# A change to a kernel

A Trainium2 kernel in raw Bass. Each change is traced through the code before it is run; then its result is given, and at the end why.

## The inputs

From the reference program:

~~~python
kernel_name = 'mk_xattn_seq_d1_seqx_r4_994c63'
~~~

The reference program's inputs, by name, type and shape:

~~~text
x: float32 [4, 1024, 256]
ctx_1024: float32 [4, 154, 256]
L0_xattn_W_qkv: float32 [256, 768]
L0_xattn_W_self_out: float32 [256, 256]
L0_xattn_W_q: float32 [256, 256]
L0_xattn_W_kv: float32 [256, 512]
L0_xattn_W_cross_out: float32 [256, 256]
L0_xattn_W1: float32 [256, 1024]
L0_xattn_b1: float32 [1024]
L0_xattn_W2: float32 [1024, 256]
L0_xattn_b2: float32 [256]
L0_xattn_ln1_scale: float32 [256]
L0_xattn_ln1_bias: float32 [256]
L0_xattn_ln2_scale: float32 [256]
L0_xattn_ln2_bias: float32 [256]
L0_xattn_ln3_scale: float32 [256]
L0_xattn_ln3_bias: float32 [256]
~~~

## The kernel

This version passes the check below. Parts that the changes do not touch are left out, as marked.

~~~python
from contextlib import ExitStack
import concourse.bass as bass
from concourse import mybir
ALU = mybir.AluOpType
ACT = mybir.ActivationFunctionType
AX = mybir.AxisListType
F32 = mybir.dt.float32
BF16 = mybir.dt.bfloat16
F32R = mybir.dt.float32r
P = 128
EPS = 1e-6
MASKED = -1e30
# ... lines 13 to 16 left out
):
    B, L, D = x.shape
    LX = ctx_in.shape[1]
# ... lines 20 to 22 left out
    KC = D // P
    FC = F // P
    HF = 512
# ... lines 26 to 47 left out
    with ExitStack() as ctx:
# ... lines 49 to 82 left out
        cT = vst_mem[:, 0:2 * KC * HF].rearrange("p (h k t) -> p h k t", h=2, k=KC)
# ... lines 84 to 112 left out
        cT_hi, cT_lo = sb("cT_hi", [P, 2, KC, HF], F32R), sb("cT_lo", [P, 2, KC, HF], F32R)
# ... lines 114 to 159 left out
        c_hi, c_lo, nxT_high, nxT_low = sem("c_hi"), sem("c_lo"), sem("nxT_high"), sem("nxT_low")
# ... lines 161 to 164 left out
        class Attention:
            def __init__(self, n, causal, nk, nkb, qp, kp_dram, v_dram, out_dram, s_banks, acc, m_banks,
# ... lines 167 to 178 left out
                self.NS = len(self.steps)
# ... lines 180 to 191 left out
                self.last = [max(s for s in range(self.NS) if self.steps[s][0] == hf) for hf in range(2)]
                self.diag = [s for s in range(self.NS) if causal and P * self.steps[s][1] >= HF * self.steps[s][0]]
# ... lines 194 to 197 left out
                self.m_free = sem(f"{n}_m_free")
                if causal:
                    self.mxc_ready = sem(f"{n}_mxc_ready")
                    self.exp_seen = sem(f"{n}_exp_seen")
                    self.mask_done = sem(f"{n}_mask_done")
                self.nm_hi = sem(f"{n}_nm_hi")
                self.rows_in = [sem(f"{n}_rows_in{i}") for i in range(2)]
                self.st_ready = sem(f"{n}_st_ready")
                self.exp_done = sem(f"{n}_exp_done")
                self.pv_done = sem(f"{n}_pv_done")
                self.acc_free = sem(f"{n}_acc_free")
                self.rs_done = sem(f"{n}_rs_done")
                self.oN_done = sem(f"{n}_oN_done")
                self.oC_ready = [sem(f"{n}_oC_ready{i}") for i in range(2)]
                self.oC_stored = [sem(f"{n}_oC_stored{i}") for i in range(2)]
            def tile_use(self, v, n):
                if isinstance(v, int) and v == 0:
                    return n
                return (self.MT + 1) * v + n - (n < self.M0)
            def turn_use(self, v):
                return (self.MT + 1) * (v + 1) - 1 + self.M0 * (v < 4 * B - 1)
        SA = Attention("S", True, L, L // P, q_parts, k_parts, v_aug, self_ctx, [0, 1, 2], [3], [(4, 5), (6, 7)],
                       units_at=(1, 7, 7, 13, 13, 17, 21, 23, 28, 30, 34, 34, 38, 38, 44, 45, 47, 49, 52, 54), turn_at=2,
                       weigh_at=(4, 0, 1, 1, 2, 1, 1, 1, 1, 1, 0, 2),
                       sums_at=(8, 1), invert_at=(10, 3), back_at=(14, 14), divide_at=(5, 4))
        XA = Attention("X", False, LX, 2, qx_parts, kx_parts, vx_aug, cross_ctx, [0, 1, 4], [5], [(2, 3), (6, 7)],
                       units_at=(0, 8, 9, 11, 15, 17), turn_at=4, weigh_at=(1, 0, 3, 2),
                       sums_at=(5, 1), invert_at=(5, 2), back_at=(6, 5), divide_at=(3, 1))
        EARLY_UNITS, EARLY_SLOTS, EARLY_FROM = 2, 12, 20
        n_slots = 6 * EARLY_SLOTS - EARLY_FROM
# ... lines 228 to 234 stand in the diff
            for i in range(n_slots_x)]
        def units_before_x(n):
            units = [u for slot in early_slots_x[:max(0, EARLY_SLOTS_X * (n - 2 * (B - 2)))] for u in slot]
            return len(units) + ((1, XA.M0 - 1) in units)
        PROJECT_AT = (1, 2)
        LAG = 2
        TAIL = LAG + 1
        PROBS_STEPS = NPT // 4
        def order_heads(copy, dst, src, c, done):
            for k in range(KC):
                for j in range(2):
                    copy(ordered(dst, k, c, j), heads(src, k, c, j)).then_inc(done, 1)
        def ordered(w, k, c, j):
            return w[:, k, P * c:P * c + P].rearrange("p (g j d a) -> p j g d a", g=2, j=2, d=DK)[:, j]
        def heads(w, k, c, j):
            return w[:, k, P * c:P * c + P].rearrange("p (a j g d) -> p j g d a", g=2, j=2, d=DK)[:, j]
        def keys_of(a, v):
            width = a.nkb * P
            at = 0 if a.causal else width * (v // 4)
            return k_st[v % 4][:, :, at:at + width]
        def unit_banks(a, use, ring):
            x, y = a.m_banks[use % ring]
            return bank[:, x:y + 1, :]
        def fill_stacks(eng, w, filled):
            eng.memset(q_st[w][:, :, :].rearrange("p i t -> p (i t)").bitcast(F32), 0.0).then_inc(filled, 1)
            eng.memset(k_st[w][:, :, :].rearrange("p i t -> p (i t)").bitcast(F32), 1.0).then_inc(filled, 1)
        def sequence(eng, a, slot):
            for q in range(4 * B * a.NS + max(TAIL, a.divide_at[1] + 1)):
                slot(q, 0)
        block = ctx.enter_context(nc.Block())
        @block.sync
        def _(sp):
# ... lines 267 to 289 left out
            def store_a(b, more, ahead, then=None):
                for hf in range(2):
                    for s in range(4):
                        if then and s == 2:
                            then(hf)
# ... lines 295 to 301 left out
                    if ahead:
                        sp.wait_ge(A.nx_ready, 2 * b + 2 + hf + 1)
                        load_x(A, x, b + 2, hf)
                if more:
# ... lines 306 to 349 left out
            def first_stacks(hf):
                if hf == 0:
# ... lines 352 to 354 left out
                    load_stacks(SA, 0, 0)
            def second_stacks(hf):
                if hf == 0:
                    sp.wait_ge(st_filled, 2)
                    load_stacks(SA, 1, 0)
            def third_stacks(hf):
                if hf == 0:
                    rows(SA, 0, 0)
                    sp.wait_ge(st_filled, 4)
                    load_stacks(SA, 2, 0)
                else:
                    load_values(SA, 1, 0)
# ... lines 367 to 369 left out
            for s in range(8):
                sp.wait_ge(A.parts_stored[s], 16 + 16 * B)
            for s in range(2):
                sp.wait_ge(v_stored[s], 16 + 16 * B)
                sp.wait_ge(px_stored[s], 16 + 16 * B)
            sp.wait_ge(vx_stored, 16 + 16 * B)
            def attention(a, then, ahead):
                def store(v0, b):
                    u = v0 // 2 + 2 * b
                    for hf in range(2):
                        sp.wait_ge(a.oC_ready[hf], 1 + u + 1)
                        sp.dma_start(one(a.out_dram, u).rearrange("u p t -> p (u t)")[:, HF * hf:HF * hf + HF],
                                     oC[:, hf]).then_inc(a.oC_stored[hf], 16)
                def window(v0, b):
                    v = v0 + 4 * b
                    if v0 + 3 < 4 * B and (v0 or a is SA):
                        if v0:
                            sp.wait_ge(a.st_ready, 4 * a.NS * v)
                        else:
                            sp.wait_ge(st_filled, 6)
                        load_stacks(a, v0 + 3, b, "qk" if a.causal else "q")
                    if v0 + 1 < 4 * B:
                        rows(a, v0 + 1, b)
                    if v0 + 3 < 4 * B and v0 % 2 == 0:
                        sp.wait_ge(a.pv_done, PROBS_STEPS + a.NS * v)
                        load_values(a, v0 + 3, b)
                    if v0 and v0 % 2 == 0:
                        store(v0 - 1, b)
                for hf in range(2):
                    sp.sem_inc(a.oC_stored[hf], 16)
# ... lines 400 to 409 stand in the diff
                    sp.wait_ge(a.oC_stored[hf], 16 + 16 * 2 * 2)
                ahead()
                store(4 * B - 1, 0)
            def load_dense(ph, src, cdram, b, hf):
                load_x(ph, src, b, hf)
                sp.dma_start(cT[:, hf], cdram[bass.ds(2 * b, 2)].rearrange("c p t -> p c t")[:, :, HF * hf:HF * hf + HF]
                             ).then_inc(ph.x_in[hf], 16)
            def first_c():
                for hf in range(2):
                    load_dense(C, x, self_ctx, 0, hf)
                for dst, src in ((w1_sb, w1), (w2_sb, w2)):
                    sp.dma_start(dst[:, :, :], src.rearrange("(k p) n -> p k n", p=P)).then_inc(w_ffn, 16)
            for s in range(2):
                sp.sem_inc(x1_stored[s], 16)
            for s in range(4):
                sp.sem_inc(C.parts_stored[s], 16)
            def sums_c(b, hf, more):
                sp.wait_ge(C.xn_done, 2 + 2 * (2 * b + hf) + 2)
                sp.dma_start(tokens(x1_dram, b, hf), xn[:, hf]).then_inc(x1_stored[hf], 16)
                if more:
                    load_dense(C, x, self_ctx, b + 1, hf)
            def ahead_c():
                for hf in range(2):
                    sums_c(0, hf, True)
                sp.wait_ge(k_spare, 2)
                for v in range(2):
                    load_stacks(XA, v, 0, "k")
            attention(SA, first_c, ahead_c)
            def keys_x(v):
                sp.wait_ge(k_spare, v + 1)
                load_stacks(XA, v, 0, "k")
# ... lines 441 to 448 left out
            for hf in range(2):
                sp.wait_ge(SA.oC_stored[hf], 16 + 16 * 2 * B)
# ... lines 451 to 454 left out
            load_stacks(XA, 0, 0, "q")
            sums_c(2, 1, True)
            products_c(1, 1)
            load_stacks(XA, 1, 0, "q")
            for hf in range(2):
# ... lines 460 to 462 left out
                if hf:
                    load_stacks(XA, 2, 0, "q")
            products_c(3, 0)
            rows(XA, 0, 0)
            products_c(3, 1)
            sp.wait_ge(v_spare, 2)
            load_values(XA, 1, 0)
            load_stacks(XA, 3, 0, "q")
# ... lines 471 to 474 left out
            def load_c(b, hf):
                if b == B - 1:
                    for half in range(2):
                        sp.wait_ge(XA.oC_stored[half], 16 + 16 * 2 * B)
                sp.dma_start(cT[:, hf], cross_ctx[bass.ds(2 * b, 2)].rearrange("c p t -> p c t")[:, :, HF * hf:HF * hf + HF]
# ... lines 480 to 486 left out
            attention(XA, first_e, lambda: None)
# ... lines 488 to 508 left out
        def _(pe):
# ... lines 510 to 519 left out
            def product(dst, terms, between=None):
                for j, (a_hi, a_lo, b_hi, b_lo) in enumerate(terms):
                    if between and j:
                        between(j - 1)
# ... lines 524 to 564 left out
            def values_a(b, hf, i, ahead, between):
                if ahead:
                    pe.wait_ge(A.nxT_ready, KC * (2 * b + hf + 1) + i + 1)
                for t in range(2 * i, 2 * i + 2):
# ... lines 569 to 571 left out
                    if t == 2 * i:
                        between(hf, 6 + 4 * i)
                last.then_inc(v_ready, 1)
                between(hf, 7 + 4 * i)
            def dense_a(b, more, early=None):
                def between(hf, j):
                    if early:
                        first_tiles(SA, early[EARLY_SLOTS * hf + j], EARLY_UNITS)
                for hf in range(2):
                    n = 2 * b + hf
                    ahead = hf == 0 or more
                    pe.wait_ge(nxT_low_a, KC * n + KC)
                    for s in range(4):
# ... lines 585 to 590 left out
                        product(bank[:, 2 + s % 2], [(wqk_hi[:, k, P * s:P * s + P], wqk_lo[:, k, P * s:P * s + P],
                                                      nxT_hi[:, hf, k, :], nxT_lo[:, hf, k, :]) for k in range(KC)],
                                lambda _, j=j: between(hf, j)).then_inc(A.p_ready, 1)
                        between(hf, j + 1)
                        if s == 0:
# ... lines 596 to 598 left out
                            if ahead:
                                transposes(A, n + 1, 1 - hf, 0)
                        if s == 2:
                            pe.wait_ge(w_low_a, 2 * KC + KC)
                            values_a(b, hf, 0, ahead, between)
# ... lines 604 to 611 left out
                    values_a(b, hf, 1, ahead, between)
# ... lines 613 to 630 left out
            def attention(a, ahead):
                pe.sem_inc(a.pv_done, PROBS_STEPS)
                def scores(v0, b, s, i):
                    v, w = v0 + 4 * b, v0 % 4
                    hf, kb, lo, n = a.steps[s]
                    m = a.s_banks[(4 * (a.NS * v0 + s) + i) % a.SB]
                    if s == 0 and i == 0:
                        pe.wait_ge(a.rows_in[v0 % 2], 4 * 16 * (v0 // 2 + 2 * b + 1))
                    pe.wait_ge(a.exp_done, 4 * (a.NS * v + s) + i + 1)
                    rows = slice(HALF * (i % 2), HALF * (i % 2) + HALF)
                    pe.matmul(bank[:, m, 0:n], keys_of(a, v0)[rows, i // 2, P * kb:P * kb + P],
                              q_st[w][rows, i // 2, lo:lo + n], start=True, stop=True).then_inc(a.st_ready, 1)
                def weigh(v0, b, s):
# ... lines 644 to 651 left out
                    else:
                        pe.wait_ge(a.exp_done, a.SB + 4 * (a.NS * v + s) + 4)
                    for i in range(4):
                        pt = (4 * (a.NS * v0 + s) + i) % NPT
# ... lines 656 to 660 left out
                def slot(q, b):
                    v0, s = q // a.NS, q % a.NS
                    for i in range(5):
                        if i == a.weigh_at[s] and 0 <= q - LAG < 4 * B * a.NS:
                            weigh((q - LAG) // a.NS, b, (q - LAG) % a.NS)
# ... lines 666 to 672 left out
                    if v0 >= 4 * B - 2:
                        ahead(q - (4 * B - 2) * a.NS)
# ... lines 675 to 678 left out
            def project_c(b, hf, i):
                n = 2 * b + hf
                pe.wait_ge(C.x_in[hf], 32 * b + 32)
                pe.wait_ge(C.xn_done, 2 + 2 * n + i - 1)
                for t in range(2 * i, 2 * i + 2):
                    for k in range(KC):
                        last = pe.matmul(bank[:, 4 + i, D * (t % 2):D * (t % 2) + D], cT[:, hf, k, P * t:P * t + P],
                                         wso_sb[:, k, :], start=(k == 0), stop=(k == KC - 1))
                last.then_inc(C.o_ready, 1)
            def ahead_c(step):
                if step == 3:
                    pe.wait_ge(SA.m_free, (SA.MT + 1) * 4 * B)
                    pe.wait_ge(w_late, 16 * 4)
                if step in (3, 7, 11, 15):
                    project_c(0, step // 8, step // 4 % 2)
            attention(SA, ahead_c)
            def dense_c(b, more, early=None):
                def between(hf, j):
                    units = early[EARLY_SLOTS_X * hf + j] if early else []
                    if units:
                        pe.wait_ge(C.nxT_ready, 4 * b + 2 * hf + 2)
                    first_tiles(XA, units, EARLY_UNITS_X)
                for hf in range(2):
                    n = 2 * b + hf
                    done = units_before_x(n)
                    if done:
                        pe.wait_ge(XA.m_free, done)
                    transposes(C, n, hf, 6)
                    for i in range(2):
                        if more:
                            project_c(b + 1, hf, i)
                        between(hf, i)
                    pe.wait_ge(C.nxT_ready, 2 * n + 2)
# ... lines 712 to 718 stand in the diff
                dense_c(b, True)
            dense_c(B - 2, True, early_slots_x[:2 * EARLY_SLOTS_X])
            dense_c(B - 1, False, early_slots_x[2 * EARLY_SLOTS_X:])
            pe.wait_ge(C.lo_ready, 2 + 2 * 2 * B)
# ... lines 723 to 729 stand in the diff
                                   [(cT_hi[:, hf, k, P * t:P * t + P], cT_lo[:, hf, k, P * t:P * t + P], wco_hi[:, k, :],
# ... lines 731 to 742 stand in the diff
                for hf in range(2):
                    n = 2 * b + hf
                    ahead = hf == 0 or more
                    pe.wait_ge(nxT_low, 2 * n + 2)
                    for f in range(FC):
                        pe.wait_ge(h_evac, 2 + FC * n + f - 1)
                        product(bank[:, f % 2], [(w1_hi[:, k, P * f:P * f + P], w1_lo[:, k, P * f:P * f + P],
                                                  nT_hi[:, hf, k, :], nT_lo[:, hf, k, :]) for k in range(KC)]
                                ).then_inc(h_ready, 1)
                        if f in PROJECT_AT and ahead:
                            pe.wait_ge(XA.acc_free, 2 + 2 * 4 * B)
                            project_e(b + hf, 1 - hf, PROJECT_AT.index(f))
                    pe.wait_ge(w_low, 4)
                    def part_in(f):
                        pe.wait_ge(h_lo, HRING + FC * n + f + 1)
                    for i in range(2):
                        pe.wait_ge(y_done, 2 + 2 * n + i - 1)
                        for t in range(2 * i, 2 * i + 2):
                            if t == 0:
                                part_in(0)
                            last = product(bank[:, 6 + i, D * (t % 2):D * (t % 2) + D],
                                           [(hT_hi[:, f, P * t:P * t + P], hT_lo[:, f, P * t:P * t + P], w2_hi[:, f, :], w2_lo[:, f, :])
                                            for f in range(FC)], (lambda f: part_in(f + 1)) if t == 0 else None)
                        last.then_inc(f_ready, 1)
                        if i == 0 and ahead:
                            transposes(E, n + 1, 1 - hf, 2)
            pe.wait_ge(XA.exp_done, XA.SB + 4 * 4 * B * XA.NS)
            pe.wait_ge(w_low, 3)
            for b in range(B - 1):
                dense_e(b, True)
            dense_e(B - 1, False)
        @block.scalar
        def _(act):
            act.sem_inc(v_evac, 2)
            act.sem_inc(h_evac, 2)
            act.sem_inc(SA.exp_done, SA.SB)
            act.sem_inc(XA.exp_done, XA.SB)
# ... lines 780 to 784 left out
            def high(ph, use, dst, src):
                act.wait_ge(ph.p_ready, use + 1)
                act.copy(dst, src).then_inc(ph.hi_ready, 1)
            def values_a(b, hf, i):
                act.wait_ge(v_ready, 5 * b + 2 * hf + i + 1)
                for t in range(2 * i, 2 * i + 2):
                    last = act.copy(vst[:, hf, t, :, 0:DK],
                                    bank[:, i, D * (t % 2):D * (t % 2) + D].rearrange("p (h d) -> p h d", d=DK))
                last.then_inc(v_evac, 1)
            def tokens_high(n, hf, k):
                act.wait_ge(A.nxT_ready, KC * n + k + 1)
                act.copy(nxT_hi[:, hf, k, :], nxT[:, hf, k, :]).then_inc(nxT_high_a, 1)
            def dense_a(b, more):
                for hf in range(2):
                    n = 2 * b + hf
                    ahead = hf == 0 or more
                    for s in range(4):
                        act.wait_ge(A.parts_stored[4 * hf + s], 16 * b + 16)
                        high(A, 10 * b + 4 * hf + s, parts[:, hf, s, 0, :], bank[:, 2 + s % 2, :])
                        if s == 0 and ahead:
                            scaled(A, 0, n + 1, 1 - hf, 0)
                        if s in (1, 2) and ahead:
# ... lines 807 to 810 left out
                    if hf == 0:
                        act.wait_ge(ctp_ready, b + 1)
                        act.copy(cxT[:, :, :], bank[:, 0, 0:KC * LX].rearrange("p (k t) -> p k t", k=KC)).then_inc(cxT_ready, 1)
                    if hf == 0:
                        act.wait_ge(cxT_ready, b + 1)
                        act.copy(cxT_hi[:, :, :], cxT[:, :, :]).then_inc(cxT_high, 1)
# ... lines 817 to 822 left out
                for kb in range(2):
                    last = act.copy(vstx[:, kb, :, 0:DK], bank[0:KPX, 0, D * kb:D * kb + D].rearrange("p (h d) -> p h d", d=DK))
                last.then_inc(v_evac, 1)
            act.wait_ge(w_qkv_in, 16)
            for c in range(4):
                order_heads(act.copy, wqk_hi, wqkv_sb, c, w_high_a)
            for k in range(KC):
                act.copy(wv_hi[:, k, :], wqkv_sb[:, k, 2 * D:3 * D]).then_inc(w_high_a, 1)
            act.wait_ge(w_in, 16 * 8)
            act.wait_ge(ones_ok, 7)
            scaled(A, 0, 0, 0, 0)
            for k in range(KC):
                tokens_high(0, 0, k)
            for c in range(2):
                order_heads(act.copy, wkx_hi, wkv_sb, c, w_high_a)
            for k in range(KC):
                act.copy(wvx_hi[:, k, :], wkv_sb[:, k, D:2 * D]).then_inc(w_high_a, 1)
            for b in range(B - 1):
                dense_a(b, True)
            dense_a(B - 1, False)
            def attention(a, ahead):
                def slot(q, b):
                    v0, s = q // a.NS, q % a.NS
                    if v0 >= 4 * B:
                        return
                    v = v0 + 4 * b
                    n = a.steps[s][3]
                    step = a.NS * v + s
                    act.wait_ge(a.pv_done, step + 1)
                    if a is SA and q < PROBS_STEPS:
                        for part in range(2):
                            act.wait_ge(A.parts_stored[2 * q + part], 16 + 16 * B)
                    if a is XA and q == 2:
                        act.wait_ge(C.lo_ready, 2 + 2 * 2 * B)
                    if a is XA and q in (2, 3):
                        for c in range(2):
                            act.wait_ge(C.parts_stored[2 * (q - 2) + c], 16 + 16 * B)
                    for i in range(4):
                        act.wait_ge(a.st_ready, 4 * step + i + 1)
# ... lines 862 to 869 stand in the diff
            for b in range(B):
                for hf in range(2):
                    n = 2 * b + hf
                    scaled(C, 1, n, hf, 6)
                    for c in range(2):
                        act.wait_ge(C.parts_stored[2 * hf + c], 16 * b + 16)
                        high(C, 2 * n + c, parts_c[:, hf, c, 0, :], bank[:, c, :])
            def context_high(b, hf):
# ... lines 878 to 886 stand in the diff
                for k in range(KC):
                    act.wait_ge(E.nxT_ready, 2 * n + k + 1)
                    act.copy(nT_hi[:, hf, k, :], nxT[:, hf, k, :]).then_inc(nxT_high, 1)
            def dense_e(b, more):
                for hf in range(2):
                    n = 2 * b + hf
                    for f in range(FC + 1):
                        if f < FC:
                            act.wait_ge(h_ready, FC * n + f + 1)
                            act.wait_ge(h_lo, FC * n + f + 1)
                            act.activation(hT[:, f % HRING, :], bank[:, f % 2, :], ACT.Relu, bias=b1_sb[:, f:f + 1]).then_inc(h_evac, 1)
                        if f:
                            act.wait_ge(h_evac, 2 + FC * n + f)
                            act.copy(hT_hi[:, f - 1, :], hT[:, (f - 1) % HRING, :]).then_inc(h_hi, 1)
                    if more:
# ... lines 902 to 908 stand in the diff
            for b in range(B - 1):
                dense_e(b, True)
            dense_e(B - 1, False)
        @block.vector
        def _(dve):
            fill_stacks(dve, 0, ones_ok)
            dve.memset(vst[:, :, :, :, DK:NV].rearrange("p a t h e -> p (a t h) e"), 1.0).then_inc(ones_ok, 1)
            dve.memset(vstx[:, :, :, DK:NV].rearrange("p k h e -> p (k h) e"), 1.0).then_inc(ones_ok, 1)
            dve.memset(mx[:, :, :, :].rearrange("p a b c -> p (a b c)"), LOWEST).then_inc(ones_ok, 1)
            dve.memset(nx_mem[:, 2 * VCOLS - 32 + NV:2 * VCOLS], 0.0).then_inc(ones_ok, 1)
            dve.memset(partsx[:, :, :, LX:2 * P].rearrange("p c s t -> p (c s) t").bitcast(F32), 0.0).then_inc(ones_ok, 1)
            for ph, k in ((A, 10), (C, 2)):
                dve.sem_inc(ph.lo_ready, k)
            for ph in (C, E):
                dve.sem_inc(ph.xn_done, 2)
            dve.sem_inc(y_done, 2)
            dve.sem_inc(h_lo, HRING)
            for a in (SA, XA):
                dve.sem_inc(a.acc_free, 2)
                for hf in range(2):
                    dve.sem_inc(a.oC_ready[hf], 1)
            def moments(ph, src, n, hf):
                if src is xn:
                    dve.wait_ge(ph.xn_done, 2 + 2 * n + 2)
                for t in range(TT):
                    last = dve.bn_stats(stats[:, hf, t, :], src[:, hf, t, :])
                last.then_inc(ph.stat_done, 1)
                dve.wait_ge(ph.stat_done, n + 1)
                dve.sem_inc(ph.stat_seen, 1)
                for t in range(TT):
                    last = dve.bn_aggr(mv[:, hf, t, :], stats[:, hf, t, :])
                last.then_inc(ph.var_ready, 1)
            def normalize(ph, src, n, hf):
                dve.wait_ge(ph.rstd_ready, n + 1)
                for t in range(TT):
                    last = dve.tensor_scalar(nx[:, hf, t, :], src[:, hf, t, :], mv[:, hf, t, 0:1], rstd[:, hf, t:t + 1],
                                             ALU.subtract, ALU.mult)
                last.then_inc(ph.nx_ready, 1)
            def low(ph, use, part, src):
                dve.wait_ge(ph.hi_ready, use + 1)
                dve.tensor_tensor(part[:, 1, :], src, part[:, 0, :].bitcast(F32), ALU.subtract).then_inc(ph.lo_ready, 1)
            def max_tile(a, v0, b, n, ring):
# ... lines 951 to 954 left out
                dve.tensor_reduce(mx[:, par, part].rearrange("p (j y) -> p j y", j=2)[:, :, blocks.start:blocks[-1] + 1:blocks.step],
# ... lines 956 to 960 left out
            def negate(a, v0, b, ring):
# ... lines 962 to 968 left out
                dve.scalar_tensor_tensor(nm[:, par, 1, :], bank[0:32, m, 0:P], -1.0, nm[:, par, 0, :].bitcast(F32),
                                         ALU.mult, ALU.subtract).then_inc(a.m_free, 1)
# ... lines 971 to 978 left out
            def tokens_low(n, hf, k):
                dve.wait_ge(nxT_high_a, KC * n + k + 1)
                dve.tensor_tensor(nxT_lo[:, hf, k, :], nxT[:, hf, k, :], nxT_hi[:, hf, k, :].bitcast(F32),
                                  ALU.subtract).then_inc(nxT_low_a, 1)
            def dense_a(b, more, early=None):
                def between(hf, j):
                    if early:
                        first_tiles(SA, early[EARLY_SLOTS * hf + j], EARLY_UNITS)
                for hf in range(2):
                    n = 2 * b + hf
                    if more:
                        moments_a(b + 1, hf)
                    for s in range(4):
                        j = 2 * s if s < 3 else 8
                        between(hf, j)
                        low(A, 10 * b + 4 * hf + s, parts[:, hf, s], bank[:, 2 + s % 2, :])
                        between(hf, j + 1)
                        if s == 1 and more:
                            normalize(A, xt, n + 2, hf)
                        if s == 2:
                            for j in range(2):
                                between(hf, 6 + j)
                    if hf == 0:
                        dve.wait_ge(cxT_high, b + 1)
                        dve.tensor_tensor(cxT_lo[:, :, :], cxT[:, :, :], cxT_hi[:, :, :].bitcast(F32), ALU.subtract).then_inc(cxT_low, 1)
                    for j in range(2):
                        between(hf, 10 + j)
                for c in range(2):
                    low(A, 10 * b + 8 + c, partsx[:, c, :, 0:LX], bank[:, 2 + c, 0:LX])
            def heads_low(c):
                for k in range(KC):
                    for j in range(2):
                        dve.wait_ge(w_high_a, 2 * KC * c + 2 * k + j + 1)
                        dve.tensor_tensor(ordered(wqk_lo, k, c, j), heads(wqkv_sb, k, c, j),
                                          ordered(wqk_hi, k, c, j).bitcast(F32), ALU.subtract).then_inc(w_low_first, 1)
# ... lines 1014 to 1025 left out
                dense_a(B - 3 + i, i < 2, early_slots[2 * EARLY_SLOTS * i:2 * EARLY_SLOTS * (i + 1)])
            def attention(a, ahead):
                def turn_sums(v0, b, hf):
                    v = v0 + 4 * b
                    dve.wait_ge(a.oN_done, 2 + 2 * v + hf - 1)
                    dve.wait_ge(a.pv_done, PROBS_STEPS + a.NS * v + a.last[hf] + 1)
                    dve.transpose(oT[:, hf].rearrange("p c d -> p (c d)"), bank[:, a.acc[hf % a.AB], :]).then_inc(a.acc_free, 1)
                def invert(v0, b, hf):
                    n = 2 * (v0 + 4 * b) + hf
                    dve.wait_ge(a.acc_free, 2 + n + 1)
                    dve.reciprocal(rs[:, hf, :], oT[:, hf, :, DK]).then_inc(a.rs_done, 1)
                def turn_back(v0, b, hf):
                    v, u = v0 + 4 * b, v0 // 2 + 2 * b
                    dve.wait_ge(a.oN_done, 2 + 2 * v + hf + 1)
                    dve.wait_ge(a.oC_stored[hf], 16 * u + 16)
                    dve.transpose(oC[:, hf, :], oN[:, hf].rearrange("p c d -> p (c d)")).then_inc(a.oC_ready[hf], 1)
                def window(v0):
                    for n in range(a.MT + 1):
                        if n == a.M0:
                            negate(a, v0 + 1, 0, a.MB)
                        for hf in range(2):
                            v1 = v0 - hf
                            if n == a.sums_at[hf] and v1 >= 0:
                                turn_sums(v1, 0, hf)
                        for hf in range(2):
                            v1 = v0 - hf
                            if n == a.invert_at[hf] and v1 >= 0:
                                invert(v1, 0, hf)
                        for hf in range(2):
                            v1 = v0 - hf
                            if n == a.back_at[hf] and v1 >= 0 and v1 % 2:
# ... lines 1057 to 1062 stand in the diff
                        negate(a, v0 + 1, 0, a.MB)
                    for hf in range(2):
                        v1, s1 = divmod(q - LAG, a.NS)
                        if 4 * B - 2 - hf <= v1 < 4 * B and s1 == a.last[hf]:
                            turn_sums(v1, 0, hf)
                            invert(v1, 0, hf)
                        v1, s1 = divmod(q - TAIL, a.NS)
                        if 4 * B - 2 - hf <= v1 and v1 % 2 and s1 == a.last[hf]:
                            turn_back(v1, 0, hf)
                    ahead(q - (4 * B - 2) * a.NS)
                for v0 in range(4 * B - 2):
                    window(v0)
                for q in range((4 * B - 2) * a.NS, 4 * B * a.NS + TAIL):
                    slot(q)
            def weights_split(w, hi, lo, n):
                dve.tensor_copy(hi[:, :, :], w[:, :, :]).then_inc(w_high, 1)
                dve.wait_ge(w_high, n)
                dve.tensor_tensor(lo[:, :, :], w[:, :, :], hi[:, :, :].bitcast(F32), ALU.subtract).then_inc(w_low, 1)
            def residual(ph, b, hf, i, o_bank, per):
                n = 2 * b + hf
                dve.wait_ge(ph.x_in[hf], per * b + per)
                dve.wait_ge(ph.o_ready, 2 * n + i + 1)
                dve.tensor_tensor(xn[:, hf, 2 * i:2 * i + 2, :], xt[:, hf, 2 * i:2 * i + 2, :],
                                  bank[:, o_bank + i, :].rearrange("p (t d) -> p t d", t=2), ALU.add).then_inc(ph.xn_done, 1)
            def sums_c(b, hf):
                dve.wait_ge(x1_stored[hf], 16 * b + 16)
                for i in range(2):
                    residual(C, b, hf, i, 4, 32)
                moments(C, xn, 2 * b + hf, hf)
            def ahead_c(step):
                if step in (9, 17):
                    sums_c(0, step // 16)
                if step == 15:
                    dve.wait_ge(SA.pv_done, PROBS_STEPS + (4 * B - 2) * SA.NS)
                    normalize(C, xn, 0, 0)
            attention(SA, ahead_c)
            def dense_c(b, more, early=None):
                def between(hf, j):
                    if early:
                        first_tiles(XA, early[EARLY_SLOTS_X * hf + j], EARLY_UNITS_X)
                for hf in range(2):
                    n = 2 * b + hf
                    if hf == 0 or more:
                        normalize(C, xn, n + 1, 1 - hf)
                    between(hf, 0)
# ... lines 1108 to 1125 stand in the diff
                    dve.tensor_tensor(nT_lo[:, hf, k, :], nxT[:, hf, k, :], nT_hi[:, hf, k, :].bitcast(F32),
                                      ALU.subtract).then_inc(nxT_low, 1)
            def sums_e(b, hf, i, o_bank=4):
                dve.wait_ge(y_stored[hf], 16 * b + 16)
                residual(E, b, hf, i, o_bank, 16)
            def ahead_e(step):
                if step == 1:
# ... lines 1133 to 1149 stand in the diff
                    scaled_low(0, 0)
            attention(XA, ahead_e)
            def dense_e(b, more):
                for hf in range(2):
                    n = 2 * b + hf
                    ahead = hf == 0 or more
                    for f in range(FC):
                        dve.wait_ge(h_hi, FC * n + f + 1)
                        dve.tensor_tensor(hT_lo[:, f, :], hT[:, f % HRING, :], hT_hi[:, f, :].bitcast(F32), ALU.subtract).then_inc(h_lo, 1)
                        if f > PROJECT_AT[0] and f - PROJECT_AT[0] <= 2 and ahead:
                            sums_e(b + hf, 1 - hf, f - PROJECT_AT[0] - 1)
                        if f == PROJECT_AT[0] + 3 and ahead:
# ... lines 1162 to 1169 stand in the diff
                    for i in range(2):
# ... lines 1171 to 1177 stand in the diff
            for b in range(B - 1):
                dense_e(b, True)
            dense_e(B - 1, False)
        @block.gpsimd
        def _(pool):
            pool.memset(ident[:, :], 0.0).then_inc(pool_const, 1)
            pool.memset(minus_half[:, :], -0.5).then_inc(pool_const, 1)
            pool.memset(eps_sb[:, :], EPS).then_inc(pool_const, 1)
            pool.memset(eye[:, :], 0.0).then_inc(pool_const, 1)
            pool.memset(below[:, :], 0.0).then_inc(pool_const, 1)
            pool.wait_ge(pool_const, 5)
            pool.affine_select(out=ident[:, :], in_=ident[:, :], compare_op=ALU.not_equal, fill=1.0, base=0,
                               pattern=[[1, P]], channel_multiplier=-1).then_inc(consts_ok, 1)
            for j in range(2):
                pool.affine_select(out=eye[:, HALF:P], in_=eye[:, HALF:P], compare_op=ALU.not_equal, fill=1.0, base=HALF * j,
                                   pattern=[[1, HALF]], channel_multiplier=-1).then_inc(eyes_ok, 1)
                pool.wait_ge(eyes_ok, j + 1)
            for j in range(2):
                rows = below[HALF * j:HALF * j + HALF, :]
                pool.affine_select(out=rows, in_=rows, compare_op=ALU.is_ge, fill=MASKED, base=0,
                                   pattern=[[-1, P]], channel_multiplier=1).then_inc(eyes_ok, 1)
                pool.wait_ge(eyes_ok, 3 + j)
            fill_stacks(pool, 1, st_filled)
            def deviation(ph, n, hf):
                pool.wait_ge(ph.var_ready, n + 1)
                pool.tensor_tensor(veps[:, hf, :], mv[:, hf, :, 1], eps_sb[:, :], ALU.add).then_inc(ph.eps_done, 1)
                pool.wait_ge(ph.eps_done, n + 1)
                pool.tensor_tensor(rstd[:, hf, :], veps[:, hf, :], minus_half[:, :], ALU.pow).then_inc(ph.rstd_ready, 1)
            def tokens_low(n, hf, k):
                pool.wait_ge(nxT_high_a, KC * n + k + 1)
                pool.tensor_tensor(nxT_lo[:, hf, k, :], nxT[:, hf, k, :], nxT_hi[:, hf, k, :].bitcast(F32),
                                   ALU.subtract).then_inc(nxT_low_a, 1)
            def dense_a(b, more):
                for hf in range(2):
                    if more:
                        deviation(A, 2 * (b + 1) + hf, hf)
                    for k in range(KC):
                        if hf == 0 or more:
                            tokens_low(2 * b + hf + 1, 1 - hf, k)
            def weights_low(lo, raw, hi, use):
                pool.wait_ge(w_high_a, use + 1)
                pool.tensor_tensor(lo, raw, hi.bitcast(F32), ALU.subtract).then_inc(w_low_a, 1)
# ... lines 1220 to 1241 left out
            for a in (SA, XA):
                pool.sem_inc(a.oN_done, 2)
            def attention(a, ahead):
                def mask(v0, b, s):
                    for p in range(2):
                        use = 4 * (a.NS * v0 + s) + 2 * p
                        pool.wait_ge(a.exp_done, a.SB + use + 2 + 4 * b * 4 * a.NS)
# ... lines 1249 to 1259 left out
                def slot(q, b):
                    v0, s = q // a.NS, q % a.NS
# ... lines 1262 to 1267 left out
                    if v0 >= 4 * B - 2:
                        ahead(q - (4 * B - 2) * a.NS)
                sequence(pool, a, slot)
            def spare_keys(w):
                pool.wait_ge(SA.st_ready, 4 * SA.NS * (4 * B - 3 + w))
                spare = k_st[w][:, :, :].rearrange("p i t -> p (i t)").rearrange("p (x t) -> p x t", t=2 * P)[:, :, LX:2 * P]
                pool.memset(spare.bitcast(F32), 0.0).then_inc(k_spare, 1)
            def ahead_c(step):
                if step in (2, 6):
                    pool.wait_ge(w_late, 16 * 4)
                    order_heads(pool.tensor_copy, wqx_sb, wq_sb, step // 4, w_ordered)
                if step in (7, 8, 15):
                    spare_keys({7: 0, 8: 1, 15: 2}[step])
                if step in (11, 19):
                    deviation(C, step // 16, step // 16)
            attention(SA, ahead_c)
            spare_keys(3)
            def dense_c(b, more):
                for hf in range(2):
                    n = 2 * b + hf
                    if more:
# ... lines 1289 to 1300 left out
            def ahead_e(step):
                if step == 4:
                    biased_e(0, 0)
            attention(XA, ahead_e)
            def dense_e(b, more):
                for hf in range(2):
                    n = 2 * b + hf
                    if hf == 0 or more:
# ... lines 1309 to 1332 left out
~~~

## The check

Each version is built for the chip and then run in the instruction-level simulator with its race detector on. The run must end, and the outputs must be finite and agree with the reference within bounds. A version can fail by a data race, a semaphore race, a deadlock, NaN or inf, wrong values, a read of memory that it has not written, or a refusal by the build. The simulator fills memory that was never written with NaN and refuses most reads of bytes that still belong to an earlier tile. The race detector takes semaphore waits and drains, with what follows from them, as order. Queue order serves between TensorE's matmuls and transposes, except in the row-tile case below; on another engine it does not order a compute instruction's write after an earlier compute instruction's read, whatever the distance. It also counts as data races, when nothing orders them, two engines on one PSUM bank and 32-partition quadrant, reads included; two matmuls from different row tiles of one tiling mode into one bank and quadrant; and two Pool instructions in which different Q7 cores both read or both write the same 16 partitions, the cores being counted from each operand's start partition. A wait on an engine's compute instruction covers its earlier compute instructions. Most reads of SBUF or PSUM bytes last written under another tensor's name are refused, padding included.

## Change 1, to the kernel above

~~~diff
--- before.py
+++ after.py
@@ -228,7 +228,7 @@
         early_slots = [[]] * EARLY_FROM + [
             [(x // SA.MT, x % SA.MT) for x in range(2 * SA.MT * i // n_slots, 2 * SA.MT * (i + 1) // n_slots)]
             for i in range(n_slots)]
-        EARLY_UNITS_X, EARLY_SLOTS_X, EARLY_FROM_X = 2, 4, 2
+        EARLY_UNITS_X, EARLY_SLOTS_X, EARLY_FROM_X = 2, 3, 0
         n_slots_x = 4 * EARLY_SLOTS_X - EARLY_FROM_X
         early_slots_x = [[]] * EARLY_FROM_X + [
             [(x // XA.MT, x % XA.MT) for x in range(2 * XA.MT * i // n_slots_x, 2 * XA.MT * (i + 1) // n_slots_x)]
@@ -400,10 +400,15 @@
                 window(0, 0)
                 for w in range(1, 4 * (B - 1) + 1):
                     window(w, 0)
+                    if a is XA and w == 6:
+                        for hf in range(2):
+                            sp.wait_ge(a.oC_stored[hf], 16 + 16 * 2)
+                        then()
                 for hf in range(2):
                     sp.wait_ge(a.oC_stored[hf], 16 + 16 * 2)
                 window(4 * (B - 1) + 1, 0)
-                then()
+                if a is SA:
+                    then()
                 for w in range(2, 4):
                     window(4 * (B - 1) + w, 0)
                 for hf in range(2):
@@ -712,7 +717,8 @@
                     for c in range(2):
                         pe.wait_ge(C.lo_ready, 2 + 2 * n + c - 1)
                         project(bank[:, c], wqx_sb, slice(P * c, P * c + P), nxT[:, hf]).then_inc(C.p_ready, 1)
-                        between(hf, 2 + c)
+                        if c == 0:
+                            between(hf, 2)
             pe.wait_ge(SA.exp_done, SA.SB + 4 * 4 * B * SA.NS)
             pe.wait_ge(w_ordered, 2 * 2 * KC)
             for b in range(B - 2):
@@ -723,7 +729,7 @@
             pe.wait_ge(SA.acc_free, 2 + 2 * 4 * B)
             def project_e(b, hf, i, o_bank=4):
                 n = 2 * b + hf
-                pe.wait_ge(c_lo, n + 1)
+                pe.wait_ge(c_lo, KC * n + KC)
                 pe.wait_ge(E.xn_done, 2 + 2 * n + i - 1)
                 for t in range(2 * i, 2 * i + 2):
                     last = product(bank[:, o_bank + i, D * (t % 2):D * (t % 2) + D],
@@ -731,12 +737,12 @@
                                      wco_lo[:, k, :]) for k in range(KC)])
                 last.then_inc(E.o_ready, 1)
             def ahead_e(step):
-                if step == 2:
+                if step == 1:
                     pe.wait_ge(XA.m_free, (XA.MT + 1) * 4 * B)
                     pe.wait_ge(w_low, 1)
-                if step in (3, 4):
-                    project_e(0, 0, step - 3, 2)
-                if step == 7:
+                if step in (1, 2):
+                    project_e(0, 0, step - 1, 2)
+                if step == 6:
                     transposes(E, 0, 0, 2)
             attention(XA, ahead_e)
             def dense_e(b, more):
@@ -862,8 +868,7 @@
                         use = 4 * (a.NS * v0 + s) + i
                         act.activation(probs[:, use % NPT, 0:n], bank[:, a.s_banks[use % a.SB], 0:n], ACT.Exp,
                                        scale=SCALE).then_inc(a.exp_done, 1)
-                    if v0 >= 4 * B - 2:
-                        ahead(q - (4 * B - 2) * a.NS)
+                    ahead(q - (4 * B - 2) * a.NS)
                 sequence(act, a, slot)
             act.wait_ge(A.lo_ready, 10 + 10 * B)
             attention(SA, lambda step: None)
@@ -878,9 +883,10 @@
                 act.wait_ge(c_in[hf], 16 * b + 16)
                 act.copy(cT_hi[:, hf], cT[:, hf]).then_inc(c_hi, 1)
             def ahead_e(step):
-                if step == 0:
-                    act.wait_ge(XA.st_ready, 4 * XA.NS * (4 * B - 3))
-                    context_high(0, 0)
+                if step in (-20, -12):
+                    hf = (step + 20) // 8
+                    act.wait_ge(XA.st_ready, 4 * XA.NS * (9 + 2 * hf))
+                    context_high(0, hf)
             attention(XA, ahead_e)
             def scaled_e(n, hf):
                 scaled(E, 2, n, hf, 2)
@@ -902,7 +908,6 @@
                         context_high(b + 1, hf)
                     if hf == 0 or more:
                         scaled_e(n + 1, 1 - hf)
-            context_high(0, 1)
             scaled_e(0, 0)
             act.wait_ge(w_high, 2)
             act.copy(w2_hi, w2_sb[:, :, :]).then_inc(w_high, 1)
@@ -1057,6 +1062,8 @@
                                 turn_back(v1, 0, hf)
                         if n < a.MT:
                             max_tile(a, v0 + 2, 0, n, a.MB)
+                        if a is XA and v0 in (11, 12) and n in (2, 4):
+                            context_low(v0 - 11, v0 - 11, n // 4)
                 def slot(q):
                     v0, s = q // a.NS, q % a.NS
                     if v0 + 1 < 4 * B and s == a.turn_at // 5:
@@ -1108,18 +1115,18 @@
                     if more:
                         sums_c(b + 1, hf)
                     between(hf, 1)
+                    between(hf, 2)
                     for c in range(2):
                         low(C, 2 * n + c, parts_c[:, hf, c], bank[:, c, :])
-                        between(hf, 2 + c)
             dve.wait_ge(SA.pv_done, PROBS_STEPS + 4 * B * SA.NS)
             for b in range(B - 2):
                 dense_c(b, True)
             dense_c(B - 2, True, early_slots_x[:2 * EARLY_SLOTS_X])
             dense_c(B - 1, False, early_slots_x[2 * EARLY_SLOTS_X:])
             weights_split(wco_sb, wco_hi, wco_lo, 1)
-            def context_low(n, hf):
+            def context_low(n, hf, k):
                 dve.wait_ge(c_hi, n + 1)
-                dve.tensor_tensor(cT_lo[:, hf], cT[:, hf], cT_hi[:, hf].bitcast(F32), ALU.subtract).then_inc(c_lo, 1)
+                dve.tensor_tensor(cT_lo[:, hf, k], cT[:, hf, k], cT_hi[:, hf, k].bitcast(F32), ALU.subtract).then_inc(c_lo, 1)
             def scaled_low(n, hf):
                 for k in range(KC):
                     dve.wait_ge(nxT_high, 2 * n + k + 1)
@@ -1133,17 +1140,15 @@
                     dve.wait_ge(w_ffn, 16 * 2)
                     dve.wait_ge(XA.st_ready, 4 * XA.NS * (4 * B - 2))
                     dve.tensor_copy(w1_hi[:, :, :], w1_sb[:, :, :]).then_inc(w_high, 1)
-                if step in (3, 5):
-                    k = step // 4
+                if step in (4, 6):
+                    k = step // 5
                     dve.wait_ge(w_high, 2)
                     dve.tensor_tensor(w1_lo[:, k, :], w1_sb[:, k, :], w1_hi[:, k, :].bitcast(F32), ALU.subtract).then_inc(w_low, 1)
-                if step == 2:
-                    context_low(0, 0)
-                if step == 4:
-                    for i in range(2):
-                        sums_e(0, 0, i, 2)
+                if step in (2, 3):
+                    sums_e(0, 0, step - 2, 2)
+                if step == 3:
                     moments(E, xn, 0, 0)
-                if step == 6:
+                if step == 5:
                     dve.wait_ge(XA.pv_done, PROBS_STEPS + (4 * B - 2) * XA.NS)
                     normalize(E, xn, 0, 0)
                 if step == 2 * XA.NS:
@@ -1162,8 +1167,8 @@
                             moments(E, xn, n + 1, 1 - hf)
                     if ahead:
                         normalize(E, xn, n + 1, 1 - hf)
-                    if more:
-                        context_low(n + 2, hf)
+                    for k in range(KC) if more else ():
+                        context_low(n + 2, hf, k)
                     if ahead:
                         scaled_low(n + 1, 1 - hf)
                     dve.wait_ge(xb_ready, n + 1)
@@ -1171,7 +1176,6 @@
                         dve.wait_ge(f_ready, 2 * n + i + 1)
                         dve.tensor_tensor(xn[:, hf, 2 * i:2 * i + 2, :], xt[:, hf, 2 * i:2 * i + 2, :],
                                           bank[:, 6 + i, :].rearrange("p (t d) -> p t d", t=2), ALU.add).then_inc(y_done, 1)
-            context_low(1, 1)
             dve.wait_ge(w_high, 3)
             dve.tensor_tensor(w2_lo, w2_sb[:, :, :], w2_hi.bitcast(F32), ALU.subtract).then_inc(w_low, 1)
             dve.wait_ge(XA.pv_done, PROBS_STEPS + 4 * B * XA.NS)
~~~

### Trace

1. Hunks in order.
 - `EARLY_SLOTS_X, EARLY_FROM_X` go from 4, 2 to 3, 0.
 - SP calls `then()` for XA after `window(6)`, not after `window(4 * (B - 1) + 1)`.
 - PE `dense_c` has three `between` slots.
 - PE `project_e` waits `c_lo >= KC * n + KC`; `ahead_e` projects at steps 1 and 2 into banks 2 and 3 and transposes at step 6.
 - ACT calls `ahead` at every slot; `context_high(0, hf)` moves to steps -20 and -12.
 - DVE: `context_low` is split per `k` and placed in windows 11 and 12; `dense_c` slots, sums, moments, normalize and `w1_lo` move; the trailing `context_low(1, 1)` goes, as does ACT's trailing `context_high(0, 1)`.

2. Sizes. `EARLY_SLOTS` feeds three dense batches from `B - 3`. The literals 11, 12, -20 and -12 fit B = 4 and XA.NS = 4 (four `weigh_at` entries): (4B-2)*4 = 56, so step -20 is q = 36 (head 9, slot 0) and step -12 is q = 44 (head 11, slot 0). Their waits `4 * XA.NS * (9 + 2 * hf)` are 144 and 176, exactly the scores before those slots, already met. MT is read as 6 from `units_at`.

3. Early slots. n_slots_x = 12 and 12 units give one per slot; `[:6]` and `[6:]` split them. PE for n = 4: transposes, project, slot 0, project, slot 1, product c0, slot 2, product c1. DVE: slot 0, `sums_c`, slot 1, slot 2, both `low`. Does DVE slot 2 before `low` c0 close a cycle? PE reaches slot 2 after product c0, which needs `lo_ready >= 2n+1`; product c1 needs 2n+2. Both come from earlier n (initial 2). Closed. `sums_c` needs `o_ready` from the second project, issued before PE slot 1. Closed.

4. Banks 6 and 7 with slot 0 now live at n = 4: can a unit overwrite transposes still being read? `pe.wait_ge(C.nxT_ready, 4 * b + 2 * hf + 2)` gives 10 = 2*4+2 for b = 2, hf = 0, so ACT has read them. The other way, `units_before_x(5)` covers three slots, and `XA.m_free` is awaited before `transposes`. At n = 7 it covers nine slots plus the turn after (1, M0-1), which with M0 = 1 sits in slot 6. The counts agree.

5. Operands of the first unit. `load_stacks(XA, 0, 0, "q")` stands before `sums_c(2, 1, True)`, whose sums come from DVE's dense_c(1). Head 1 units start at n = 6; its q load follows `products_c(1, 1)`. The waits inside `first_tiles` are left out. On the printed order SP needs nothing from n = 4 to supply head 0.

6. SP at w = 6. Stores at w = 2, 4, 6 are u = 0, 1, 2. Can the wait for 16+32 be filled by store 2 while store 1 is in flight? Store 2 waits `oC_ready >= 4`, and DVE's `turn_back` for u = 2 first waits `oC_stored >= 16*2+16` = 48. Store 1 has fully landed before store 2 is issued, which matters because the Trainium skill's DMA page warns that two DMAs in flight can fill one count together. Closed. Batch 0 of `cross_ctx` is u = 0 and 1, so the read has its data. `first_e`'s body is left out, apart from `load_c`.

7. Destination bytes of the earlier load. `cT` is a view of `vst_mem`, last read by `project_c` for b = 3. DVE's residual waited `o_ready`, and SP work for that batch follows `xn_done` or `parts` waits before XA attention. `cT_hi` and `cT_lo` are their own `sb` allocations, so no stack bytes lie beneath them.

8. Can ACT at q = 36 wait for ever on `c_in[0]`? SP must finish window 6, whose `store(5, 0)` needs DVE `turn_back(5)` at window 5 n = 6 and window 6 n = 5. Those need PE around head 6 or 7 and ACT exps before q = 36. No cycle. DVE window 11 waits `c_hi >= 1` (ACT q = 36), and window 12 waits 2 (ACT q = 44, head 11); head 11's negation precedes window 12. No cycle.

9. `c_lo` values: window 11, n = 2 and 4, k = 0 and 1 gives 2; window 12 gives 4. `project_e` n = 0 needs 2, n = 1 needs 4. In `dense_e` n = 0, `context_low(2, 0, k)` brings 6, what `project_e(1, 0, …)` needs at hf = 1. The overwrite of `cT_lo[:, 0]` follows DVE's residual, which waited `E.o_ready`. SP's reload is left out, and whether it names `c_lo` is not visible.

10. `context_low` is a late-bound name; the SA call short-circuits on `a is XA`. The loop variable `n` is passed as `n // 4`, giving 0 and 1. The `[P, HF]` slices are legal SBUF operands.

11. PE step 1 is q = 57 and waits all `XA.m_free`. The last turn (`turn_at=4`) is in PE slot 56, and DVE `negate(15)` is at the head of slot(56) (`turn_at // 5` = 0). DVE window 13 before it needs `pv_done` of head 13, weighed no later than slot 57 and before that slot's `ahead`. No cycle. Banks 2 and 3 are free of maxima once `m_free` is complete; scores use 0, 1, 4 and accumulation 5.

12. DVE step 2 waits `o_ready` 1 from PE step 1; step 3 waits 2 from PE step 2. PE slot 58 starts head 14 in bank 5 after `turn_sums(13, 0, 1)` at DVE q = 57. Satisfied. DVE reads bank 2 while PE writes bank 3: different banks.

13. `moments` at step 3 waits `xn_done` 4. `normalize` at step 5 needs `rstd_ready`; Pool's printed hook is `biased_e(0, 0)` at step 4, and where its deviation sits is left out. By q = 60 Pool needs at most head 14 hf 0's inverse, made at DVE q = 59 if `last[0]` is 1. The `pv_done` wait guarding `nx` bytes stays. PE step 6 transposes after `nx_ready`, which follows DVE's reads of banks 2 and 3.

14. `w1_lo` at steps 4 and 6 gives k = 0 and 1; `w_high` 2 was reached at step 1. The `w_low` order stays wco, w1, w1, w2, so PE's waits for 3 and 4 hold. The removed ACT call is replaced at q = 44, the removed DVE one at window 12.

15. Weighing. No printed line yields a race or a cycle. The riskiest new access is the early reload of `cT` with `cross_ctx` at w = 6; it is closed by `sp.wait_ge(a.oC_stored[hf], 16 + 16 * 2)` and DVE's own `oC_stored` wait. Residual risk lies in the left-out `first_e` and the left-out SP waits. The forecast is a pass.

Verdict before the run: it passes the check (chance of passing: 80 in 100).

### Result

The version failed with a data race.

~~~text
RaceCondition: Single-core race (core 0)
WRITE(cT_hi) without proper synchronization with prior op WRITE(q_st0) that updates X_stack_in0 to 272, but this WRITE only waited on X_stack_in0 >= 256. The prior op is SDMA packets on HWDGE queue of SP (qSPDynamicHW) engines 0,1,2,3,4,5,6,7,8,9,10,11,12,13,14,15 (#463 on engine 0).
Prior Instruction I-756 :  SP DMACopy wait:S[X_st_ready]>=144 out=[dt.float32@q_st0_set:[[2048, 32], [1, 1], [1, 2048]]] in=[dt.float32@qx_parts_set+1572864:[[2048, 16], [0, 2], [1, 2048]]] queue=qSPDynamicHW mode=Copy oob_is_err=True cce_op=AluOpType.bypass single_packet=False ant_dge_precooked=False  update:S[X_stack_in0]+=16
Current Instruction I-12191 : ACT TensorCopy wait:S[c_in0]>=16 out=[dt.float32r@cT_hi_set:[[2048, 128], [1, 1024]]] in=[dt.float32@vst_mem_set:[[2176, 128], [1, 1024]]]  update:S[c_hi]++1
~~~

## Trying a fix

The message sets ACT's `context_high(0, 0)` against SP's load into `q_st0`, so `cT_hi` shares bytes with that stack. SP's wait for `X_st_ready` 144 = 4*4*9 is `window(9, 0)`, whose `load_stacks(a, v0 + 3, ...)` brings head 12, and the DMA of it that the message names raises `X_stack_in0` to 272; ACT is only ordered behind 256, head 8's load. The change set this off with `if step in (-20, -12)` and `(9 + 2 * hf)`: the old wait, `4 * B - 3` = 13 heads, was the end of head 12's scores. The second half rises from behind all scores to 176, the same slip. `context_low` in windows 11 and 12 likewise leaves step 2 and the end of attention, likely over stack bytes too. A repair has to put each half back behind its stacks' last scores, yet supply half 0's low part before PE's step 1 ends.

~~~diff
--- before.py
+++ after.py
@@ -884,7 +884,7 @@
                 act.copy(cT_hi[:, hf], cT[:, hf]).then_inc(c_hi, 1)
             def ahead_e(step):
-                if step in (-20, -12):
-                    hf = (step + 20) // 8
-                    act.wait_ge(XA.st_ready, 4 * XA.NS * (9 + 2 * hf))
+                if step in (0, 7):
+                    hf = step // 7
+                    act.wait_ge(XA.st_ready, 4 * XA.NS * (4 * B - 3 + 3 * hf))
                     context_high(0, hf)
             attention(XA, ahead_e)
@@ -1063,6 +1063,4 @@
                         if n < a.MT:
                             max_tile(a, v0 + 2, 0, n, a.MB)
-                        if a is XA and v0 in (11, 12) and n in (2, 4):
-                            context_low(v0 - 11, v0 - 11, n // 4)
                 def slot(q):
                     v0, s = q // a.NS, q % a.NS
@@ -1141,4 +1139,9 @@
                     dve.wait_ge(XA.st_ready, 4 * XA.NS * (4 * B - 2))
                     dve.tensor_copy(w1_hi[:, :, :], w1_sb[:, :, :]).then_inc(w_high, 1)
+                    for k in range(KC):
+                        context_low(0, 0, k)
+                if step == 2 * XA.NS + TAIL - 1:
+                    for k in range(KC):
+                        context_low(1, 1, k)
                 if step in (4, 6):
                     k = step // 5
~~~

ACT now writes half 0 after 208 scores, past head 12, and half 1 after all 256. DVE writes `cT_lo` half 0 after 224 scores and half 1 in its last slot, step 10. PE's step 1 needs `c_lo` 2; DVE's step 1 needs only PE's weighing earlier in slot 57 and ACT's slot 56, so no cycle. Counts stay 2, then 4. The risks are left-out waits: SP's reload of `cT`, a `c_lo` count in old units, Pool's deviation before the earlier normalize. Chance of passing: 71 in 100.

The patched version passed the check.

The pass confirms that the new places order `cT_hi` after head 12's load; the patched version was not run on a chip. It cures the fault, but takes back the earlier places of these copies (ACT's slots in heads 9 and 11, DVE's windows 11 and 12), and 256 for half 1 is likely more order than needed. The message names half 0 of `cT_hi` alone: that half 1 had the same fault was inferred, and that `cT_lo` lies over stack bytes was a guess. The moves of neither were tested alone. The forecast's "needs only" is false: DVE's step 1 also waits `w_ffn`, `XA.st_ready` and, in `turn_sums`, `oN_done`.

## Why change 1 failed

A write over shared bytes must be ordered after every earlier read and every earlier write of them, loads included. The rule on the load, from the Trainium skill's page on DMA, is that a transfer's data has landed only at the full increment. The old wait met both: head 12 had been scored, and its scores likely waited for its load (PE's stack wait is left out). A chip would be harmed: if the DMA lands last `cT_hi` is ruined, otherwise head 12's queries are.

The trace in hindsight. Step 7 went wrong: "`cT_hi` and `cT_lo` are their own `sb` allocations, so no stack bytes lie beneath them." The printed `sb("cT_hi", ...)` call does not show where the tensor lies, so separateness was assumed.

The removed ACT line gave the clue. It waited for `XA.st_ready` before writing `cT_hi`, which no score matmul names. Its value marked the end of the last head with `v0 % 4` equal to 0, hence a claim on that head's stack.

Step 2 computed the two new values and called them "already met", but never asked what the old value had protected. ACT's exp loop had already waited for those scores, so the new waits add no order. Comparing the first with SP's `window(9, 0)` would have shown a load released at the same value.

Step 8 tested these slots only for cycles. Step 15 then said "No printed line yields a race or a cycle", which is false of the moved ACT copy, and named the `cT` reload as the riskiest access, passing over the `cT_hi` write.

To carry over. When a change moves a write earlier and lowers the wait before it, work out which reader or load the old value covered. Treat a wait on a semaphore unrelated to the written name as a sign of shared bytes until the placement is seen.
